# Expert-weight split schedule, batched Pool row bookkeeping, early fill-row store with grouped register loads, and activation-table preparation in the graph-attention MoE kernel

A Trainium2 kernel in raw Bass, reviewed for correctness before it was run.

## The reference

~~~python
import numpy as np
import jax
import jax.numpy as jnp
def _softmax(x, axis=-1):
    return jax.nn.softmax(x, axis=axis)
def _gelu(x):
    return jax.nn.gelu(x, approximate=True)
def _silu(x):
    return jax.nn.silu(x)
def _sigmoid(x):
    return jax.nn.sigmoid(x)
def _layernorm(x, axis=-1, eps=1e-05):
    m = jnp.mean(x, axis=axis, keepdims=True)
    v = jnp.var(x, axis=axis, keepdims=True)
    return (x - m) / jnp.sqrt(v + eps)
def _scatter_add(tgt, idx, src, axis=0):
    return tgt.at[idx].add(src)
def _segment_sum(src, seg, n):
    return jax.ops.segment_sum(src, seg, n)
kernel_name = 'mk_adj_ffn_d1_adj_r2_cf4da2'
def setup_inputs(seed: int=0):
    np.random.seed(seed)
    _w = jnp.asarray
    def _rec_inputs():
        import jax
        import jax.numpy as jnp
        _gk = jax.random.key(seed)
        x = -0.000929 + 1 * jax.random.normal(jax.random.fold_in(_gk, 1), (64, 128, 128), jnp.float32)
        _w = (1.0 + jnp.arange(128, dtype=jnp.float32)) ** (-0.5)
        _w = _w / _w.mean()
        _pij = jnp.clip(0.125 * _w[:, None] * _w[None, :], 0.0, 1.0)
        _a = jax.random.uniform(jax.random.fold_in(_gk, 2), (64, 128, 128)) < _pij
        _a = jnp.logical_or(_a, jnp.eye(128, dtype=bool))
        _af = _a.astype(jnp.float32)
        adj = _af
        return (x, adj)
    x, adj = _rec_inputs()
    def _L0_gnn_setup():
        import jax, jax.numpy as jnp
        import numpy as np
        B, N = (1, 2048)
        D_IN, D_OUT, H = (128, 128, 8)
        HD = D_OUT // H
        NEG = -9000000000000000.0
        def _xavier(key, shape):
            lim = np.sqrt(6.0 / (shape[0] + shape[1])).astype(np.float32)
            return jax.random.uniform(key, shape, jnp.float32, -lim, lim)
        key = jax.random.key(seed)
        ks = jax.random.split(key, 8)
        x = jax.random.normal(ks[0], (B, N, D_IN), jnp.float32)
        adj = (jax.random.uniform(ks[1], (B, N, N)) < 0.05).astype(jnp.float32)
        idx = jnp.arange(N)
        adj = adj.at[:, idx, idx].set(1.0)
        Wq = _xavier(ks[2], (D_IN, D_OUT))
        bq = jnp.zeros((D_OUT,), jnp.float32)
        Wk = _xavier(ks[3], (D_IN, D_OUT))
        bk = jnp.zeros((D_OUT,), jnp.float32)
        Wv = _xavier(ks[4], (D_IN, D_OUT))
        bv = jnp.zeros((D_OUT,), jnp.float32)
        Wo = _xavier(ks[5], (D_OUT, D_OUT))
        bo = jnp.zeros((D_OUT,), jnp.float32)
        return dict(x=x, adj=adj, Wq=Wq, bq=bq, Wk=Wk, bk=bk, Wv=Wv, bv=bv, Wo=Wo, bo=bo)
    _L0_gnn_all = _L0_gnn_setup()
    _L0_gnn_in = {k: v for k, v in _L0_gnn_all.items() if k in ('Wq', 'bq', 'Wk', 'bk', 'Wv', 'bv', 'Wo', 'bo')}
    del _L0_gnn_all
    def _L0_ffn_setup():
        import jax, jax.numpy as jnp
        import numpy as np
        D_MODEL = 128
        N_EXPERTS = 16
        HIDDEN = 256
        SCALE = 0.02
        key = jax.random.key(seed)
        ks = jax.random.split(key, 5)
        x = jax.random.normal(ks[0], (4, 4096, D_MODEL), dtype=jnp.float32)
        gate_w = jax.random.normal(ks[1], (D_MODEL, N_EXPERTS), dtype=jnp.float32) * SCALE
        gate_b = jnp.zeros((N_EXPERTS,), dtype=jnp.float32)
        w1 = jax.random.normal(ks[2], (N_EXPERTS, D_MODEL, HIDDEN), dtype=jnp.float32) * SCALE
        w2 = jax.random.normal(ks[3], (N_EXPERTS, D_MODEL, HIDDEN), dtype=jnp.float32) * SCALE
        w3 = jax.random.normal(ks[4], (N_EXPERTS, HIDDEN, D_MODEL), dtype=jnp.float32) * SCALE
        return {'x': x, 'gate_w': gate_w, 'gate_b': gate_b, 'w1': w1, 'w2': w2, 'w3': w3}
    _L0_ffn_all = _L0_ffn_setup()
    _L0_ffn_in = {k: v for k, v in _L0_ffn_all.items() if k in ('gate_w', 'gate_b', 'w1', 'w2', 'w3')}
    del _L0_ffn_all
    return {'x': x, 'adj': adj, 'L0_gnn_Wq': _L0_gnn_in['Wq'], 'L0_gnn_bq': _L0_gnn_in['bq'], 'L0_gnn_Wk': _L0_gnn_in['Wk'], 'L0_gnn_bk': _L0_gnn_in['bk'], 'L0_gnn_Wv': _L0_gnn_in['Wv'], 'L0_gnn_bv': _L0_gnn_in['bv'], 'L0_gnn_Wo': _L0_gnn_in['Wo'], 'L0_gnn_bo': _L0_gnn_in['bo'], 'L0_ffn_gate_w': _L0_ffn_in['gate_w'], 'L0_ffn_gate_b': _L0_ffn_in['gate_b'], 'L0_ffn_w1': _L0_ffn_in['w1'], 'L0_ffn_w2': _L0_ffn_in['w2'], 'L0_ffn_w3': _L0_ffn_in['w3']}
def reference(x, adj, L0_gnn_Wq, L0_gnn_bq, L0_gnn_Wk, L0_gnn_bk, L0_gnn_Wv, L0_gnn_bv, L0_gnn_Wo, L0_gnn_bo, L0_ffn_gate_w, L0_ffn_gate_b, L0_ffn_w1, L0_ffn_w2, L0_ffn_w3):
    import jax
    import jax.numpy as jnp
    def _L0_gnn_ref(x, adj, Wq, bq, Wk, bk, Wv, bv, Wo, bo):
        import jax, jax.numpy as jnp
        import numpy as np
        B, N = (1, 2048)
        D_IN, D_OUT, H = (128, 128, 8)
        HD = D_OUT // H
        NEG = -9000000000000000.0
        def _xavier(key, shape):
            lim = np.sqrt(6.0 / (shape[0] + shape[1])).astype(np.float32)
            return jax.random.uniform(key, shape, jnp.float32, -lim, lim)
        b, n, _ = x.shape
        def split_heads(t):
            return t.reshape(b, n, H, HD).transpose(0, 2, 1, 3)
        q = split_heads(x @ Wq + bq)
        k = split_heads(x @ Wk + bk)
        v = split_heads(x @ Wv + bv)
        scores = jnp.einsum('bhqd,bhkd->bhqk', q, k) / np.float32(np.sqrt(HD))
        scores = jnp.where(adj[:, None, :, :] > 0, scores, jnp.float32(NEG))
        attn = jax.nn.softmax(scores, axis=-1)
        out = jnp.einsum('bhqk,bhkd->bhqd', attn, v)
        out = out.transpose(0, 2, 1, 3).reshape(b, n, D_OUT)
        return out @ Wo + bo
    def _L0_ffn_ref(x, gate_w, gate_b, w1, w2, w3):
        import jax, jax.numpy as jnp
        import numpy as np
        D_MODEL = 128
        N_EXPERTS = 16
        HIDDEN = 256
        SCALE = 0.02
        n_experts = w1.shape[0]
        logits = jnp.einsum('bsd,de->bse', x, gate_w) + gate_b
        probs = jax.nn.softmax(logits, axis=-1)
        top_probs, top_idx = jax.lax.top_k(probs, 2)
        top_probs = top_probs / jnp.sum(top_probs, axis=-1, keepdims=True)
        dispatch = jnp.sum(jax.nn.one_hot(top_idx, n_experts, dtype=x.dtype) * top_probs[..., None], axis=-2)
        h1 = jnp.einsum('bsd,edh->bseh', x, w1)
        h2 = jnp.einsum('bsd,edh->bseh', x, w2)
        hidden = jax.nn.silu(h1) * h2
        expert_out = jnp.einsum('bseh,eho->bseo', hidden, w3)
        return jnp.einsum('bseo,bse->bso', expert_out, dispatch)
    x = x + _L0_gnn_ref(_layernorm(x, axis=-1), adj, L0_gnn_Wq, L0_gnn_bq, L0_gnn_Wk, L0_gnn_bk, L0_gnn_Wv, L0_gnn_bv, L0_gnn_Wo, L0_gnn_bo)
    x = x + _L0_ffn_ref(_layernorm(x, axis=-1), L0_ffn_gate_w, L0_ffn_gate_b, L0_ffn_w1, L0_ffn_w2, L0_ffn_w3)
    return x
_drawn_inputs = setup_inputs
def setup_inputs(seed=0):
    import zlib
    import numpy as np
    out = dict(_drawn_inputs(seed))
    spreads = {'L0_gnn_bq': (0.0, 0.295),
     'L0_gnn_bk': (0.0, 0.8),
     'L0_gnn_bv': (0.0, 0.1),
     'L0_gnn_bo': (0.0, 0.1),
     'L0_ffn_gate_b': (0.0, 0.8)}
    factors = {'L0_ffn_gate_w': 8.0, 'L0_ffn_w1': 8.0, 'L0_ffn_w2': 8.0, 'L0_ffn_w3': 8.0}
    for name, (base, spread) in spreads.items():
        noise = np.random.default_rng([zlib.crc32(name.encode()), seed]).standard_normal(out[name].shape)
        drawn = base * np.exp(spread * noise) if base else spread * noise
        out[name] = jnp.asarray(drawn.astype(out[name].dtype))
    for name, factor in factors.items():
        out[name] = (out[name] * factor).astype(out[name].dtype)
    return out
~~~

## The kernel before

This version passed the check below.

Parts that the change does not touch are left out, as marked.

~~~python
from contextlib import ExitStack
import concourse.bass as bass
from concourse import mybir
F32 = mybir.dt.float32
F32R = mybir.dt.float32r
BF16 = mybir.dt.bfloat16
I32 = mybir.dt.int32
U32 = mybir.dt.uint32
ALU = mybir.AluOpType
ACT = mybir.ActivationFunctionType
AX = mybir.AxisListType
P = 128
EPS = 1e-5
NEG = -9000000000000000.0
QUAD = 4
def static(v):
    return isinstance(v, int)
def wait(eng, sem, count):
    if not static(count) or count > 0:
        eng.wait_ge(sem, count)
def graph_attention_moe(nc, x, adj, wq, bq, wk, bk, wv, bv, wo, bo, gate_w, gate_b, w1, w2, w3, out):
    G, N, D = x.shape
    E, _, HID = w1.shape
    HEADS = 8
    HD = D // HEADS
    assert N == P and D == P and HID == 2 * P and HD == 16 and G % QUAD == 0
    QSCALE = float(HD) ** -0.5
    TOKENS = G * N
    TOPK = 2
    REGION = TOKENS + P
    ROW = D + 2
    NT_MAX = TOPK * TOKENS // P + E - 1
    RING = 16
    NT = -(-NT_MAX // RING) * RING
    FILL_ROW = E * REGION
    UP, DOWN = 2 * HID, 2 * D
    CHUNK = 4
    PAIRS = 8
    LAG = 4
    TILE_LOOP = RING + LAG
    NCHUNK = G // CHUNK
    X_FIRST = min(3 * CHUNK, G)
    STATS, APPLY, XT, QKV = 5, 4, 3, 2
    T_FIRST = -STATS
    T_LOOP = 14
    T_LOOP_END = T_LOOP + (G - STATS - T_LOOP) // QUAD * QUAD
    T_LAST = G - QUAD + 13
    assert T_LOOP_END > T_LOOP
    PIECE = 128
    PIECES = E * UP // PIECE
    SPLIT_FIRST = T_LAST + 1 - PIECES
    assert E * UP == G * N and UP == 2 * DOWN and X_FIRST - 2 <= SPLIT_FIRST < T_LOOP and T_LOOP_END <= T_LAST
    xs = nc.dram_tensor("slots", (E * REGION + P, ROW), F32, kind="Internal").ap()
    ys = nc.dram_tensor("expert_rows", (TOPK * TOKENS, D), F32, kind="Internal").ap()
    with ExitStack() as ctx:
        def sb(name, shape, dt=F32):
            return ctx.enter_context(nc.sbuf_tensor(name, shape, dt))
        def sem(name):
            return ctx.enter_context(nc.semaphore(name))
        bank = [ctx.enter_context(nc.psum_tensor(f"bank{i}", [P, 512], F32)) for i in range(8)]
        score_bank, pt_bank, misc_bank = bank[0:4], bank[4:6], bank[6:8]
        with ExitStack() as first_use:
            adj_all = first_use.enter_context(nc.sbuf_tensor("adj_all", [P, G * N], F32))
            w12_sb = first_use.enter_context(nc.sbuf_tensor("w12_sb", [P, E * UP], F32))
        w12_hi, w12_lo = sb("w12_hi", [P, E * UP], F32R), sb("w12_lo", [P, E * UP], F32R)
        w3_sb = sb("w3_sb", [P, E * DOWN])
        no_edge = sb("no_edge", [P, G * N], BF16)
        x_all = sb("x_all", [P, G * D])
# ... lines 69 to 143 left out
        def cols(tensor, g, width=D):
            return tensor[:, g * width:(g + 1) * width] if static(g) else tensor[:, bass.ds(g * width, width)]
        def kept_at(g):
            return x2n_kept[:, g % 16, :] if static(g) else x2n_kept[:, bass.ds(g % 16, 1), :].squeeze(1)
        def live(g):
            return not static(g) or 0 <= g < G
        def upto(count, most=G):
            return min(count, most) if static(count) else count
        def run_steps(eng, step):
            for t in range(T_FIRST, T_LOOP):
                step(t, t % QUAD)
            with eng.Fori(T_LOOP, T_LOOP_END - QUAD + 1, QUAD) as t:
                for k in range(QUAD):
                    step(t + k, (T_LOOP + k) % QUAD)
            for t in range(T_LOOP_END, T_LAST + 1):
                step(t, t % QUAD)
        def run_tiles(eng, tile_step):
            first, last = -2, NT + 3
            start = TILE_LOOP
            end = start + (NT - 2 - start) // RING * RING
            for t in range(first, start):
                tile_step(t, t % RING)
            with eng.Fori(start, end - RING + 1, RING) as t:
                for k in range(RING):
                    tile_step(t + k, (start + k) % RING)
            for t in range(end, last):
                tile_step(t, t % RING)
        def piece_of(t):
            i = t - SPLIT_FIRST
            if static(i):
                return slice(i * PIECE, (i + 1) * PIECE) if i >= 0 else None
            return bass.ds(i * PIECE, PIECE)
        SCATTER_STEPS = {3: (11, (0,)), 0: (12, (1,)), 1: (13, (2, 3)), 2: (0, ())}
        def quad_of(t, offset):
            if static(t):
                q = (t - offset) // QUAD
                return q if 0 <= q < G // QUAD else None
            return t
        def quad_count(t, offset, each=1):
            if static(t):
                return each * ((t - offset) // QUAD + 1)
            return (t - (offset - QUAD)) * each // QUAD if each % QUAD else (t - (offset - QUAD)) * (each // QUAD)
        block = ctx.enter_context(nc.Block())
        @block.sync
        def _(sp):
            x_v = x.rearrange("g n d -> n g d")
            adj_v = adj.rearrange("g n m -> n g m")
            xa = x_all[:, :].rearrange("p (g d) -> p g d", d=D)
            aa = adj_all[:, :].rearrange("p (g d) -> p g d", d=N)
            sp.dma_start(xa[:, 0:X_FIRST, :], x_v[:, 0:X_FIRST, :]).then_inc(s["x_first_loaded"], 16)
            for dst, src in ((wq_sb, wq), (wk_sb, wk), (wv_sb, wv), (wo_sb, wo), (gw_sb, gate_w)):
                sp.dma_start(dst[:, :], src).then_inc(s["small_loaded"], 16)
            for j, src in ((0, bq), (1, bk), (2, bv)):
                sp.dma_start(bqkv[:, j:j + 1], src.rearrange("(p a) -> p a", a=1)).then_inc(s["small_loaded"], 16)
            for dst, src in ((bo_bc, bo), (gb_bc, gate_b)):
                sp.dma_start(dst[:, :], src.rearrange("(a d) -> a d", a=1).to_broadcast([P, dst.shape[1]])
                             ).then_inc(s["small_loaded"], 16)
            sp.dma_start(aa[:, 0:X_FIRST, :], adj_v[:, 0:X_FIRST, :]).then_inc(s["adj_first_loaded"], 16)
            sp.dma_start(xa[:, X_FIRST:G, :], x_v[:, X_FIRST:G, :]).then_inc(s["x_rest_loaded"], 16)
            sp.dma_start(aa[:, X_FIRST:G, :], adj_v[:, X_FIRST:G, :]).then_inc(s["adj_rest_loaded"], 16)
            w12_v = w12_sb[:, :].rearrange("p (e n) -> p e n", e=E)
            sp.dma_start(w12_v[:, :, 0:HID], w1.rearrange("e d h -> d e h")).then_inc(s["experts_loaded"], 16)
            sp.dma_start(w12_v[:, :, HID:UP], w2.rearrange("e d h -> d e h")).then_inc(s["experts_loaded"], 16)
            w3_v = w3_sb[:, :].rearrange("p (e n) -> p e n", e=E)
            for c in range(2):
                sp.dma_start(w3_v[:, :, c * D:(c + 1) * D],
                             w3[:, c * P:(c + 1) * P, :].rearrange("e p o -> p e o")).then_inc(s["experts_loaded"], 16)
            sp.wait_ge(s["free_i_done"], 1)
            for e in range(E):
                first = sp.value_load(next_free_i[0:1, e:e + 1], min_val=e * REGION, max_val=e * REGION + TOKENS)
                sp.dma_start(xs[bass.ds(first, P), :], fill[:, :]).then_inc(s["regions_filled"], 16)
            sp.dma_start(xs[FILL_ROW:FILL_ROW + P, :], fill[:, :]).then_inc(s["regions_filled"], 16)
            for u in range(QUAD):
                sp.wait_ge(scattered[u], 16 * TOPK * (G // QUAD))
            sp.wait_ge(s["regions_filled"], 16 * (E + 1))
            sp.wait_ge(s["table_done"], 2)
            def load_tile(t, u, first_lap):
                if not first_lap:
                    wait_apart(sp, tile_scattered[u], t - u)
                row = sp.value_load(row_at[0:1, bass.ds(t, 1)], min_val=0, max_val=FILL_ROW)
                sp.dma_start(tile_in[:, u, :], xs[bass.ds(row, P), :]).then_inc(tile_loaded[u], 16)
            for t in range(RING):
                load_tile(t, t, True)
            with sp.Fori(RING, NT - RING + 1, RING) as t:
                for k in range(RING):
                    load_tile(t + k, k, False)
            for u in range(RING):
                sp.wait_ge(tile_scattered[u], 16 * (NT // RING))
            ys_v = ys[0:TOPK * TOKENS, :].rearrange("(c g p k) d -> c p g (k d)", g=CHUNK, p=P, k=TOPK)
            out_v = out.rearrange("(c g) n d -> c n g d", g=CHUNK)
            for c in range(min(PAIRS, NCHUNK)):
                sp.dma_start(pair_rows[:, c % PAIRS], ys_v[c]).then_inc(pair_loaded[c % PAIRS], 16)
            for c in range(NCHUNK):
                sp.wait_ge(s["out_done"], c + 1)
                if c + PAIRS < NCHUNK:
                    sp.dma_start(pair_rows[:, c % PAIRS], ys_v[c + PAIRS]).then_inc(pair_loaded[c % PAIRS], 16)
                sp.dma_start(out_v[c], xa[:, c * CHUNK:(c + 1) * CHUNK, :]).then_inc(s["sum_done"], 16)
            sp.wait_ge(s["sum_done"], 16 * NCHUNK)
        @block.gpsimd
        def _(pool):
# ... lines 244 to 259 left out
            g_.iota(dest[:, :, :], [[TOPK * P, QUAD], [1, TOPK]], base=0, channel_multiplier=TOPK,
                    allow_small_or_imprecise_dtypes=True).then_inc(s["const_zeroed"], 1)
            pool.wait_ge(s["const_zeroed"], 1)
            g_.affine_select(out=ident[:, :], in_=ident[:, :], compare_op=ALU.not_equal, fill=1.0, base=0,
                             pattern=[[-1, P]], channel_multiplier=1)
            g_.affine_select(out=before_bf[:, :], in_=before_bf[:, :], compare_op=ALU.is_gt, fill=0.0, base=0,
                             pattern=[[1, P]], channel_multiplier=-1)
            g_.affine_select(out=upto16[:, :], in_=upto16[:, :], compare_op=ALU.is_ge, fill=0.0, base=0,
                             pattern=[[1, E]], channel_multiplier=-1)
            g_.iota(fill[:, D + 1:D + 2].bitcast(I32), [[1, 1]], base=TOPK * TOKENS, channel_multiplier=1)
            g_.tensor_scalar(region_base[:, :], region_base[:, :], float(P), None, ALU.mult)
            g_.affine_select(out=head_of[:, :], in_=head_of[:, :], compare_op=ALU.is_ge, fill=0.0, base=0,
                             pattern=[[-HD, HEADS]], channel_multiplier=1).then_inc(s["const_zeroed"], 1)
            pool.wait_ge(s["const_zeroed"], 2)
            g_.affine_select(out=head_of[:, :], in_=head_of[:, :], compare_op=ALU.is_ge, fill=0.0, base=HD - 1,
                             pattern=[[HD, HEADS]], channel_multiplier=-1).then_inc(s["const_made"], 1)
            pool.wait_ge(s["bias_done"], 1)
            def step(t, k):
                if live(t + STATS) or live(t - 2):
                    b = (k + 1) % 2
                    if live(t + STATS):
                        wait_apart(pool, s["mv1_done"], t + STATS + 1)
                    if live(t - 2):
                        wait_apart(pool, s["mv2_done"], t - 1)
                    g_.tensor_scalar(var_eps[:, b, :], mean_var[:, b, :, 1], EPS, None, ALU.add
                                     ).then_inc(s["eps_done"], 1)
                    wait_apart(pool, s["eps_done"], t - T_FIRST + 1)
                    g_.tensor_tensor(rstd[:, b, :], var_eps[:, b, :], neg_half[:, :], ALU.pow
                                     ).then_inc(s["rstd_done"], 1)
                g = t + XT
                if live(g):
                    pool.wait_ge(s["xn_done"], g + 1)
                    g_.tensor_tensor(cols(x_all, g), cols(x_all, g), bo_bc[:, :], ALU.add).then_inc(s["x_bo_done"], 1)
                offset, us = SCATTER_STEPS[k]
                if us and quad_of(t, offset) is not None:
                    if k == 3:
                        pool.wait_ge(s["gates_done"], quad_count(t, offset))
                        pool.wait_ge(s["slot_done"], quad_count(t, offset))
                    for u in us:
                        wait_apart(pool, scattered[u], quad_count(t, offset + QUAD, 16 * TOPK))
                        g = t - offset + u if static(t) else t + (u - offset)
                        g_.tensor_copy(rows[:, u, :, D], gates[:, u, :])
                        g_.tensor_copy(rows[:, u, :, D + 1].bitcast(I32), dest[:, u, :])
                        g_.tensor_copy(slot_out[:, u, :], slot[:, u, :]).then_inc(s["rows_made"], 1)
                        wait_apart(pool, s["rows_made"], g + 1)
                        g_.tensor_scalar(dest[:, u, :], dest[:, u, :], float(QUAD * P * TOPK), None, ALU.add
                                         ).then_inc(s["dest_done"], 1)
                        wait_apart(pool, s["row_data"], g + 1)
                        for c in range(TOPK):
                            g_.indirect_dma_start(
                                out=xs, out_offset=bass.IndirectOffsetOnAxis(ap=slot_out[:, u, c:c + 1], axis=0),
                                in_=rows[:, u, c, :], in_offset=None,
                                bounds_check=FILL_ROW - 1, oob_is_err=False).then_inc(scattered[u], 16)
                        wait_apart(pool, s["dest_done"], g + 1)
            run_steps(pool, step)
            def scatter_tile(t, u):
                wait_apart(pool, s["tile_out_done"], t + 1)
                g_.indirect_dma_start(
                    out=ys, out_offset=bass.IndirectOffsetOnAxis(ap=tile_in[:, u, D + 1:D + 2].bitcast(I32), axis=0),
                    in_=tile_out[:, u, :], in_offset=None,
                    bounds_check=TOPK * TOKENS - 1, oob_is_err=False).then_inc(tile_scattered[u], 16)
            with pool.Fori(0, NT - RING + 1, RING) as t:
                for u in range(RING):
                    scatter_tile(t + u, u)
        @block.vector
        def _(dve):
            v = nc.vector
            dve.wait_ge(s["const_made"], 1)
            v.memset(q_pairs[:, :, :, :], 0.0)
            v.tensor_reduce(parity[:, :], head_of[:, :].rearrange("p (j a) -> p a j", a=2), AX.X, ALU.add
                            ).then_inc(s["parity_done"], 1)
            v.tensor_scalar(neg_ident[:, :], ident[:, :], NEG, None, ALU.mult)
# ... lines 332 to 337 left out
            dve.wait_ge(s["bias_psum"], 1)
            v.tensor_tensor(bo_bc[:, :], misc_bank[0][:, 0:D], bo_bc[:, :], ALU.add).then_inc(s["bias_done"], 1)
            dve.wait_ge(s["x_first_loaded"], 16)
            def mark_absent(first, last):
                v.tensor_scalar(no_edge[:, first * N:last * N], adj_all[:, first * N:last * N], 0.0, None, ALU.is_le
                                ).then_inc(s["mask_done"], 1)
            def route_top2(t):
                wait_apart(dve, s["logit_done"], t - 4)
                for u in range(QUAD):
                    v.max(top_val[:, u, :], logits[:, u, :]).then_inc(s["top_val_done"], 1)
                for u in range(QUAD):
                    wait_apart(dve, s["top_val_done"], t - 8 + u + 1)
                    v.max_index(top_idx[:, u, :], top_val[:, u, :], logits[:, u, :]).then_inc(s["top_idx_done"], 1)
                v.tensor_tensor(gap[:, :], top_val[:, :, 1], top_val[:, :, 0], ALU.subtract).then_inc(s["gap_done"], 1)
            def route_onehot(t):
                dve.wait_ge(s["top_idx_done"], t - 5)
                v.tensor_copy(top_f[:, :].rearrange("p (u c) -> p u c", c=TOPK), top_idx[:, :, 0:TOPK]
                              ).then_inc(s["top_f_done"], 1)
                dve.wait_ge(s["top_f_done"], quad_count(t, 9))
                v.tensor_tensor(onehot[:, :, :, :].rearrange("p u c e -> p (u c) e"),
                                expert_iota[:, :].unsqueeze(1).to_broadcast([P, QUAD * TOPK, E]),
                                top_f[:, :].unsqueeze(2).to_broadcast([P, QUAD * TOPK, E]), ALU.is_equal
                                ).then_inc(s["onehot_done"], 1)
                dve.wait_ge(s["onehot_done"], quad_count(t, 9))
                v.tensor_tensor(chosen[:, :, :], onehot[:, :, 0, :], onehot[:, :, 1, :], ALU.add
                                ).then_inc(s["chosen_done"], 1)
            def route_slots(t, misc):
                q = quad_count(t, 10)
                rank = misc[:, 256:256 + (QUAD + 1) * E].rearrange("p (u e) -> p u e", e=E)
                dve.wait_ge(s["rank_psum"], q)
                wait(dve, s["free_done"], quad_count(t, 10 + QUAD))
                v.tensor_tensor(place[:, :, :], rank[:, 0:QUAD, :],
                                next_free[:, :].unsqueeze(1).to_broadcast([P, QUAD, E]), ALU.add
                                ).then_inc(s["place_done"], 1)
                dve.wait_ge(s["place_done"], q)
                v.tensor_tensor(next_free[:, :], rank[:, QUAD, :], next_free[:, :], ALU.add).then_inc(s["free_done"], 1)
                for c in range(TOPK):
                    hot = v.tensor_tensor(place_hot[:, :, c, :], onehot[:, :, c, :], place[:, :, :], ALU.mult)
                hot.then_inc(s["place_hot_done"], 1)
                dve.wait_ge(s["place_hot_done"], q)
                wait(dve, s["rows_made"], (q - 1) * QUAD if static(q) else t - 10)
                with nc.allow_low_precision(reason="whole numbers below 2^24, exact in float32 and int32"):
                    v.tensor_reduce(slot[:, :, :].rearrange("p u c -> p (u c)"),
                                    place_hot[:, :, :, :].rearrange("p u c e -> p (u c) e"), AX.X, ALU.add
                                    ).then_inc(s["slot_done"], 1)
                dve.wait_ge(s["gap_exp_done"], q)
                v.tensor_scalar(gap_den[:, :], gap_exp[:, :], 1.0, None, ALU.add).then_inc(s["gap_den_done"], 1)
                dve.wait_ge(s["gap_den_done"], q)
                v.reciprocal(gates[:, :, 0], gap_den[:, :]).then_inc(s["gate1_done"], 1)
                dve.wait_ge(s["gate1_done"], q)
                v.tensor_tensor(gates[:, :, 1], gates[:, :, 0], gap_exp[:, :], ALU.mult).then_inc(s["gates_done"], 1)
            def split_lo(t):
                piece = piece_of(t)
                dve.wait_ge(s["w12_hi_done"], t - SPLIT_FIRST + 1)
                v.tensor_tensor(w12_lo[:, piece], w12_sb[:, piece], w12_hi[:, piece].bitcast(F32), ALU.subtract
                                ).then_inc(s["w12_lo_done"], 1)
            def step(t, k):
                m0, m1 = misc_bank[k % 2], misc_bank[(k + 1) % 2]
                if static(t) and t == X_FIRST - STATS:
                    dve.wait_ge(s["x_rest_loaded"], 16)
                if static(t) and t == -2:
                    dve.wait_ge(s["adj_first_loaded"], 16)
                    mark_absent(0, X_FIRST)
                if static(t) and t == X_FIRST - 2:
                    dve.wait_ge(s["adj_rest_loaded"], 16)
                    mark_absent(X_FIRST, G)
                def row_max(h):
                    dve.wait_ge(s["score_psum"], 2 * t + h + 1)
                    v.tensor_reduce(neg_max[:, k % 2, 4 * h:4 * h + 4],
                                    score_bank[2 * (k % 2) + h][:, :].rearrange("p (a n) -> p a n", a=4),
                                    AX.X, ALU.max, negate=True).then_inc(s["max_done"], 1)
                if live(t):
                    row_max(0)
# ... lines 411 to 432 left out
                if live(g):
                    dve.wait_ge(s["wo_psum"], g + 1)
                    dve.wait_ge(s["x_bo_done"], g + 1)
                    v.tensor_tensor(cols(x_all, g), m0[:, 0:D], cols(x_all, g), ALU.add).then_inc(s["x2_done"], 1)
                g = t + STATS
                if live(g):
# ... lines 439 to 450 left out
                if k == 0 and quad_of(t, 8) is not None:
                    if quad_of(t, 12) is not None:
                        dve.wait_ge(s["gap_exp_done"], quad_count(t, 12))
                    route_top2(t)
                if k == 1 and quad_of(t, 9) is not None:
                    route_onehot(t)
                g = t - 4
                if live(g):
# ... lines 459 to 462 left out
                    if k == 2 and quad_of(t, 10) is not None:
                        dve.wait_ge(s["rank_psum"], quad_count(t, 10))
                    v.tensor_tensor(logits[:, k, :], m1[:, P:P + E], gb_bc[:, :], ALU.add).then_inc(s["logit_done"], 1)
                g = t - 3
                if live(g):
                    dve.wait_ge(s["x2T_psum"], g + 1)
                    v.tensor_copy(x2T[:, :], m1[:, 0:P]).then_inc(s["x2T_done"], 1)
                if k == 2 and quad_of(t, 10) is not None:
                    route_slots(t, m1)
                g = t - 1
# ... lines 473 to 477 left out
                    wait(dve, s["oT_psum"], g)
                    v.tensor_tensor(o_norm[:, :].rearrange("p (h d) -> p h d", h=HEADS), o_ps[:, :, 0:HD],
                                    recip_sum[:, :].unsqueeze(2).to_broadcast([P, HEADS, HD]), ALU.mult
                                    ).then_inc(s["o_done"], 1)
                g = t - 2
                if live(g):
                    b = (k + 1) % 2
                    dve.wait_ge(s["rstd_done"], t - T_FIRST + 1)
                    wait(dve, s["x2T_psum"], g - 3)
                    wait(dve, s["x2n_kept"], g - 3)
                    v.tensor_scalar(x2n[:, (k + 2) % 4, :], cols(x_all, g), mean_var[:, b, 1, 0:1], rstd[:, b, 1:2],
                                    ALU.subtract, ALU.mult).then_inc(s["x2n_done"], 1)
                if piece_of(t - 1) is not None:
                    split_lo(t - 1)
            run_steps(dve, step)
            split_lo(T_LAST)
            dve.wait_ge(s["free_done"], G // QUAD)
            v.tensor_copy(next_free_i[:, :], next_free[:, :]).then_inc(s["free_i_done"], 1)
            v.tensor_tensor(counts[:, :], next_free[:, :], region_base[:, :], ALU.subtract).then_inc(s["counts_done"], 1)
            dve.wait_ge(s["counts_psum"], 1)
            v.tensor_scalar(ntiles_a[:, :], misc_bank[0][0:E, 0:1], float(P - 1), None, ALU.add).then_inc(s["nt_a"], 1)
            dve.wait_ge(s["nt_a"], 1)
            v.tensor_scalar(ntiles_i[:, :], ntiles_a[:, :], P.bit_length() - 1, None, ALU.arith_shift_right
                            ).then_inc(s["nt_i"], 1)
            dve.wait_ge(s["nt_i"], 1)
            v.tensor_copy(ntiles[:, :], ntiles_i[:, :]).then_inc(s["nt_f"], 1)
            dve.wait_ge(s["nt_f"], 1)
            v.tensor_scalar(jump[:, :], ntiles[:, :], -float(P), float(REGION), ALU.mult, ALU.add
                            ).then_inc(s["jump_done"], 1)
            dve.wait_ge(s["upto_psum"], 1)
            v.tensor_copy(tiles_upto[:, :], misc_bank[1][0:E, 0:1]).then_inc(s["upto_done"], 1)
# ... lines 509 to 511 left out
            dve.wait_ge(s["table_psum"], 1)
            v.tensor_scalar(expert_f[:, :], misc_bank[0][0:1, 0:NT], float(E - 1), None, ALU.min)
            v.tensor_tensor(row_f[:, :], misc_bank[1][0:1, 0:NT], tile_row0[:, :], ALU.add).then_inc(s["table_f"], 1)
            dve.wait_ge(s["table_f"], 1)
            v.tensor_scalar(w_at[:, :], expert_f[:, :], float(DOWN), None, ALU.mult).then_inc(s["table_done"], 1)
            v.tensor_scalar(row_at[:, :], row_f[:, :], float(FILL_ROW), None, ALU.min).then_inc(s["table_done"], 1)
            def tile_step(t, k):
                g = t + 1
                if not static(g) or 0 <= g < NT:
                    b = (k + 1) % 2
                    dve.wait_ge(s["tile_T_hi_done"], g + 1)
# ... lines 523 to 538 left out
            for c in range(NCHUNK):
                xc = x_all[:, c * CHUNK * D:(c + 1) * CHUNK * D].rearrange("p (g d) -> p g d", d=D)
                dve.wait_ge(pair_loaded[c % PAIRS], 16 * (c // PAIRS + 1))
                v.tensor_tensor(pair_sum[:, c % 2], pair_rows[:, c % PAIRS, :, 0:D], pair_rows[:, c % PAIRS, :, D:2 * D],
                                ALU.add).then_inc(s["table_f"], 1)
                dve.wait_ge(s["table_f"], c + 2)
                v.tensor_tensor(xc, xc, pair_sum[:, c % 2], ALU.add).then_inc(s["out_done"], 1)
        @block.scalar
        def _(act):
            a = nc.scalar
            act.wait_ge(s["const_dve"], 1)
            def step(t, k):
# ... lines 551 to 583 left out
                if us and quad_of(t, offset) is not None:
                    for u in us:
                        g = t - offset + u if static(t) else t + (u - offset)
                        act.wait_ge(s["x2n_kept"], g + 1)
                        if not static(g) or g >= QUAD:
                            act.wait_ge(scattered[u], quad_count(t, offset + QUAD, 16 * TOPK))
                        a.copy(rows[:, u, :, 0:D], kept_at(g).unsqueeze(1).to_broadcast([P, TOPK, D])
                               ).then_inc(s["row_data"], 1)
                if k == 1 and quad_of(t, 9) is not None:
                    q = quad_count(t, 9)
                    act.wait_ge(s["gap_done"], q)
                    wait(act, s["gates_done"], quad_count(t, 9 + QUAD))
                    a.activation(gap_exp[:, :], gap[:, :], ACT.Exp).then_inc(s["gap_exp_done"], 1)
                piece = piece_of(t)
                if piece is not None:
# ... lines 599 to 615 left out
            def tile_step(t, k):
                g = t + 1
                if not static(g) or 0 <= g < NT:
                    b = (k + 1) % 2
                    act.wait_ge(s["tile_T_psum"], g + 1)
                    wait(act, s["gemm1_psum"], g - 1)
                    a.copy(tile_T_hi[:, b, :], bank[6 + b][:, 0:P]).then_inc(s["tile_T_hi_done"], 1)
                if not static(t) or 0 <= t < NT:
                    b = k % 2
                    act.wait_ge(s["gemm1_psum"], t + 1)
                    wait(act, s["hidden_done"], t - 1)
                    a.activation(silu[:, b, :], bank[b][:, 0:HID], ACT.Silu).then_inc(s["silu_done"], 1)
                g = t - 3
                if not static(g) or 0 <= g < NT:
                    u = (k - 3) % RING
                    act.wait_ge(s["gemm2_psum"], g + 1)
                    if not static(g) or g >= RING:
                        act.wait_ge(tile_scattered[u], g - u)
                    a.activation(tile_out[:, u, :], bank[4 + (k + 1) % 2][:, 0:D], ACT.Copy,
                                 scale=tile_in[:, u, D:D + 1]).then_inc(s["tile_out_done"], 1)
            run_tiles(act, tile_step)
        @block.tensor
        def _(pe):
            mm, tr = nc.tensor.matmul, nc.tensor.transpose
            pe.wait_ge(s["const_dve"], 1)
            mm(misc_bank[0][:, 0:D], bv_cols[:, :], wo_sb[:, :], start=True, stop=True).then_inc(s["bias_psum"], 1)
            pe.wait_ge(s["bias_done"], 1)
            def step(t, k):
                m0, m1 = misc_bank[k % 2], misc_bank[(k + 1) % 2]
                def scores(h):
                    wait(pe, s["exp_done"], 2 * (t - 2) + h + 1)
                    at = score_bank[2 * (k % 2) + h]
                    mm(at[:, :].rearrange("p (a n) -> p a n", a=4), neg_ident[:, :],
                       cols(no_edge, t).unsqueeze(1).to_broadcast([P, 4, P]), start=True, stop=False)
                    for j in range(2):
                        last = mm(at[:, 2 * j * P:2 * (j + 1) * P], q_pairs[:, k % 2, 2 * h + j, :],
                                  k_parity[:, k % 2, :, :].rearrange("p a n -> p (a n)"), start=False, stop=(j == 1))
                    last.then_inc(s["score_psum"], 1)
                def transpose_probs(h):
                    g = t - 1
                    pe.wait_ge(s["exp_done"], 2 * g + h + 1)
                    wait(pe, s["pt1_done" if h else "pt0_done"], g)
                    for i in range(4):
                        last = tr(pt_bank[h][:, i * P:(i + 1) * P], probs[:, (k + 1) % 2, 4 * h + i, :], ident[:, :])
                    last.then_inc(s["pt_psum"], 1)
                def weigh_values(h):
                    g = t - 1
                    pe.wait_ge(s["pt1_done" if h else "pt0_done"], g + 1)
                    for head in range(4 * h, 4 * h + 4):
                        last = mm(m0[:, head * (HD + 1):(head + 1) * (HD + 1)], probsT[:, head, :],
                                  v_aug[:, (k + 3) % 4, head, :], start=True, stop=True)
                    last.then_inc(s["pv_psum"], 1)
                if live(t):
                    pe.wait_ge(s["q_spread"], t + 1)
                    if static(t):
                        pe.wait_ge(s["mask_done"], 1 if t < X_FIRST else 2)
                    scores(0)
                g = t - 2
# ... lines 674 to 711 left out
                if k == 2 and quad_of(t, 10) is not None:
                    pe.wait_ge(s["chosen_done"], quad_count(t, 10))
                    for u in range(QUAD + 1):
                        at = m1[:, 256 + u * E:256 + (u + 1) * E]
# ... lines 716 to 727 left out
                if live(g):
# ... lines 729 to 731 left out
                    wait(pe, s["logit_done"], t - 3)
                    if k == 2 and quad_of(t, 10) is not None:
                        pe.wait_ge(s["free_done"], quad_count(t, 10))
                    mm(m1[:, 0:P], wq_sb[:, :], xnT[:, b, :], start=True, stop=True)
                    mm(m1[:, P:2 * P], wk_sb[:, :], xnT[:, b, :], start=True, stop=True)
# ... lines 737 to 742 left out
            pe.wait_ge(s["passed_done"], 1)
            pe.wait_ge(s["jump_done"], 1)
            mm(misc_bank[0][0:1, 0:NT], one[0:E, :], passed[:, :], start=True, stop=True)
            mm(misc_bank[1][0:1, 0:NT], jump[:, :], passed[:, :], start=True, stop=True).then_inc(s["table_psum"], 1)
            pe.wait_ge(s["table_done"], 2)
            pe.wait_ge(s["experts_loaded"], 16 * 4)
            column_regs = [pe.alloc_register(f"columns{i}") for i in range(LAG + RING)]
            def load_columns(t):
                count = min(LAG + RING, NT - (t - LAG)) if static(t) else LAG + RING
                at = slice(t - LAG, t - LAG + count) if static(t) else bass.ds(t - LAG, count)
                pe.load(column_regs[0:count], w_at[0:1, at])
            def columns(i):
                return pe.snap(column_regs[i], min_val=0, max_val=(E - 1) * DOWN)
            def due(g):
                return not static(g) or 0 <= g < NT
            pe.wait_ge(s["w12_lo_done"], PIECES)
            def tile_step(t, k):
                i = (k - TILE_LOOP) % RING + LAG
                if static(t) and t < TILE_LOOP:
                    i = t
                    if t == 0:
                        load_columns(LAG)
                elif i == LAG:
                    load_columns(t)
                if due(t):
                    b = k % 2
                    col = columns(i)
                    pe.wait_ge(s["tile_T_hi_done"], t + 1)
                    wait(pe, s["hidden_done"], t - 1)
                    mm(bank[b][:, :], tile_T_hi[:, b, :], w12_hi[:, bass.ds(2 * col, UP)],
                       start=True, stop=False)
                    mm(bank[b][:, :], tile_T_hi[:, b, :], w12_lo[:, bass.ds(2 * col, UP)],
                       start=False, stop=False)
                    pe.wait_ge(s["tile_T_lo_done"], t + 1)
                    mm(bank[b][:, :], tile_T_lo[:, b, :], w12_hi[:, bass.ds(2 * col, UP)],
                       start=False, stop=True).then_inc(s["gemm1_psum"], 1)
                g = t - 3
                if due(g):
# ... lines 781 to 783 left out
                    for c in range(2):
                        last = mm(bank[4 + b][:, 0:D], hiddenT[:, b, c * P:(c + 1) * P],
                                  w3_sb[:, bass.ds(col + c * D, D)], start=(c == 0), stop=(c == 1))
                    last.then_inc(s["gemm2_psum"], 1)
                g = t + 2
# ... lines 789 to 802 left out
_INS = ["x", "adj", "L0_gnn_Wq", "L0_gnn_bq", "L0_gnn_Wk", "L0_gnn_bk", "L0_gnn_Wv", "L0_gnn_bv", "L0_gnn_Wo",
        "L0_gnn_bo", "L0_ffn_gate_w", "L0_ffn_gate_b", "L0_ffn_w1", "L0_ffn_w2", "L0_ffn_w3"]
def kernel(**inputs):
# ... lines 806 to 810 left out
    for name in _INS:
        a = np.ascontiguousarray(inputs[name])
        arrays[f"in_{name}"] = a
        args.append(nc.dram_tensor(f"in_{name}", a.shape, mybir.dt.from_np(a.dtype), kind="ExternalInput").ap())
    out = nc.dram_tensor("out", arrays["in_x"].shape, F32, kind="ExternalOutput").ap()
# ... lines 816 to 819 left out
~~~

## The change

The change shortens the gap between the attention phase and the expert-tile phase. The high/low weight split finishes earlier by taking double-width pieces after the main loop. Pool prepares gates, destinations and slots once per quad of graphs instead of once per graph. SP stores the constant fill row early and loads all sixteen region ends in one register load, and ScalarE runs one small Silu on idle buffers so that the Silu table is resident before the first expert tile.

~~~diff
--- before.py
+++ after.py
@@ -45,12 +45,13 @@
     T_LOOP = 14
     T_LOOP_END = T_LOOP + (G - STATS - T_LOOP) // QUAD * QUAD
     T_LAST = G - QUAD + 13
     assert T_LOOP_END > T_LOOP
-    PIECE = 128
-    PIECES = E * UP // PIECE
-    SPLIT_FIRST = T_LAST + 1 - PIECES
-    assert E * UP == G * N and UP == 2 * DOWN and X_FIRST - 2 <= SPLIT_FIRST < T_LOOP and T_LOOP_END <= T_LAST
+    PIECE = E * UP // 64
+    SPLIT_FIRST = X_FIRST - 2
+    SPLIT_STEPS = T_LOOP_END - SPLIT_FIRST + (E * UP - (T_LOOP_END - SPLIT_FIRST) * PIECE) // (2 * PIECE)
+    assert E * UP == G * N and UP == 2 * DOWN and SPLIT_FIRST < T_LOOP and SPLIT_FIRST + SPLIT_STEPS < T_LAST
+    assert (T_LOOP_END - SPLIT_FIRST) % 2 == 0
     xs = nc.dram_tensor("slots", (E * REGION + P, ROW), F32, kind="Internal").ap()
     ys = nc.dram_tensor("expert_rows", (TOPK * TOKENS, D), F32, kind="Internal").ap()
     with ExitStack() as ctx:
         def sb(name, shape, dt=F32):
@@ -169,11 +170,13 @@
             for t in range(end, last):
                 tile_step(t, t % RING)
         def piece_of(t):
             i = t - SPLIT_FIRST
-            if static(i):
-                return slice(i * PIECE, (i + 1) * PIECE) if i >= 0 else None
-            return bass.ds(i * PIECE, PIECE)
+            if not static(i):
+                return bass.ds(i * PIECE, PIECE)
+            late = max(t - T_LOOP_END, 0)
+            first = (i + late) * PIECE
+            return slice(first, first + (2 if t >= T_LOOP_END else 1) * PIECE) if 0 <= i < SPLIT_STEPS else None
         SCATTER_STEPS = {3: (11, (0,)), 0: (12, (1,)), 1: (13, (2, 3)), 2: (0, ())}
         def quad_of(t, offset):
             if static(t):
                 q = (t - offset) // QUAD
@@ -207,13 +210,16 @@
             w3_v = w3_sb[:, :].rearrange("p (e n) -> p e n", e=E)
             for c in range(2):
                 sp.dma_start(w3_v[:, :, c * D:(c + 1) * D],
                              w3[:, c * P:(c + 1) * P, :].rearrange("e p o -> p e o")).then_inc(s["experts_loaded"], 16)
+            sp.wait_ge(s["const_made"], 1)
+            sp.dma_start(xs[FILL_ROW:FILL_ROW + P, :], fill[:, :]).then_inc(s["regions_filled"], 16)
             sp.wait_ge(s["free_i_done"], 1)
+            behind = [sp.alloc_register(f"behind{e}") for e in range(E)]
+            sp.load(behind, next_free_i[0:1, 0:E])
             for e in range(E):
-                first = sp.value_load(next_free_i[0:1, e:e + 1], min_val=e * REGION, max_val=e * REGION + TOKENS)
+                first = sp.snap(behind[e], min_val=e * REGION, max_val=e * REGION + TOKENS)
                 sp.dma_start(xs[bass.ds(first, P), :], fill[:, :]).then_inc(s["regions_filled"], 16)
-            sp.dma_start(xs[FILL_ROW:FILL_ROW + P, :], fill[:, :]).then_inc(s["regions_filled"], 16)
             for u in range(QUAD):
                 sp.wait_ge(scattered[u], 16 * TOPK * (G // QUAD))
             sp.wait_ge(s["regions_filled"], 16 * (E + 1))
             sp.wait_ge(s["table_done"], 2)
@@ -290,28 +296,30 @@
                 if live(g):
                     pool.wait_ge(s["xn_done"], g + 1)
                     g_.tensor_tensor(cols(x_all, g), cols(x_all, g), bo_bc[:, :], ALU.add).then_inc(s["x_bo_done"], 1)
                 offset, us = SCATTER_STEPS[k]
+                if k == 3 and quad_of(t, offset) is not None:
+                    q = quad_count(t, offset)
+                    pool.wait_ge(s["gates_done"], q)
+                    pool.wait_ge(s["slot_done"], q)
+                    for u in range(QUAD):
+                        wait_apart(pool, scattered[u], quad_count(t, offset + QUAD, 16 * TOPK))
+                    wait_apart(pool, s["dest_done"], quad_count(t, offset + QUAD))
+                    g_.tensor_copy(rows[:, :, :, D], gates[:, :, :])
+                    g_.tensor_copy(rows[:, :, :, D + 1].bitcast(I32), dest[:, :, :])
+                    g_.tensor_copy(slot_out[:, :, :], slot[:, :, :]).then_inc(s["rows_made"], 1)
+                    wait_apart(pool, s["rows_made"], q)
+                    g_.tensor_scalar(dest[:, :, :], dest[:, :, :], float(QUAD * P * TOPK), None, ALU.add
+                                     ).then_inc(s["dest_done"], 1)
                 if us and quad_of(t, offset) is not None:
-                    if k == 3:
-                        pool.wait_ge(s["gates_done"], quad_count(t, offset))
-                        pool.wait_ge(s["slot_done"], quad_count(t, offset))
                     for u in us:
-                        wait_apart(pool, scattered[u], quad_count(t, offset + QUAD, 16 * TOPK))
                         g = t - offset + u if static(t) else t + (u - offset)
-                        g_.tensor_copy(rows[:, u, :, D], gates[:, u, :])
-                        g_.tensor_copy(rows[:, u, :, D + 1].bitcast(I32), dest[:, u, :])
-                        g_.tensor_copy(slot_out[:, u, :], slot[:, u, :]).then_inc(s["rows_made"], 1)
-                        wait_apart(pool, s["rows_made"], g + 1)
-                        g_.tensor_scalar(dest[:, u, :], dest[:, u, :], float(QUAD * P * TOPK), None, ALU.add
-                                         ).then_inc(s["dest_done"], 1)
                         wait_apart(pool, s["row_data"], g + 1)
                         for c in range(TOPK):
                             g_.indirect_dma_start(
                                 out=xs, out_offset=bass.IndirectOffsetOnAxis(ap=slot_out[:, u, c:c + 1], axis=0),
                                 in_=rows[:, u, c, :], in_offset=None,
                                 bounds_check=FILL_ROW - 1, oob_is_err=False).then_inc(scattered[u], 16)
-                        wait_apart(pool, s["dest_done"], g + 1)
             run_steps(pool, step)
             def scatter_tile(t, u):
                 wait_apart(pool, s["tile_out_done"], t + 1)
                 g_.indirect_dma_start(
@@ -374,9 +382,9 @@
                 for c in range(TOPK):
                     hot = v.tensor_tensor(place_hot[:, :, c, :], onehot[:, :, c, :], place[:, :, :], ALU.mult)
                 hot.then_inc(s["place_hot_done"], 1)
                 dve.wait_ge(s["place_hot_done"], q)
-                wait(dve, s["rows_made"], (q - 1) * QUAD if static(q) else t - 10)
+                wait(dve, s["rows_made"], quad_count(t, 10 + QUAD))
                 with nc.allow_low_precision(reason="whole numbers below 2^24, exact in float32 and int32"):
                     v.tensor_reduce(slot[:, :, :].rearrange("p u c -> p (u c)"),
                                     place_hot[:, :, :, :].rearrange("p u c e -> p (u c) e"), AX.X, ALU.add
                                     ).then_inc(s["slot_done"], 1)
@@ -489,9 +497,8 @@
                                     ALU.subtract, ALU.mult).then_inc(s["x2n_done"], 1)
                 if piece_of(t - 1) is not None:
                     split_lo(t - 1)
             run_steps(dve, step)
-            split_lo(T_LAST)
             dve.wait_ge(s["free_done"], G // QUAD)
             v.tensor_copy(next_free_i[:, :], next_free[:, :]).then_inc(s["free_i_done"], 1)
             v.tensor_tensor(counts[:, :], next_free[:, :], region_base[:, :], ALU.subtract).then_inc(s["counts_done"], 1)
             dve.wait_ge(s["counts_psum"], 1)
@@ -632,8 +639,9 @@
                     if not static(g) or g >= RING:
                         act.wait_ge(tile_scattered[u], g - u)
                     a.activation(tile_out[:, u, :], bank[4 + (k + 1) % 2][:, 0:D], ACT.Copy,
                                  scale=tile_in[:, u, D:D + 1]).then_inc(s["tile_out_done"], 1)
+            a.activation(gap_exp[:, :], gap[:, :], ACT.Silu)
             run_tiles(act, tile_step)
         @block.tensor
         def _(pe):
             mm, tr = nc.tensor.matmul, nc.tensor.transpose
@@ -754,9 +762,9 @@
             def columns(i):
                 return pe.snap(column_regs[i], min_val=0, max_val=(E - 1) * DOWN)
             def due(g):
                 return not static(g) or 0 <= g < NT
-            pe.wait_ge(s["w12_lo_done"], PIECES)
+            pe.wait_ge(s["w12_lo_done"], SPLIT_STEPS)
             def tile_step(t, k):
                 i = (k - TILE_LOOP) % RING + LAG
                 if static(t) and t < TILE_LOOP:
                     i = t
~~~

## The check

The check is the build for the chip, then a run in the instruction-level simulator with its race detector on. The run must end, and the outputs must be finite and agree with the reference within bounds. The ways it can end:

A. it passes
B. a data race: two accesses to the same memory (SBUF, PSUM or DRAM) that nothing orders, a PSUM bank conflict among them
C. a semaphore race: a wait that different increments can meet, or an increment or clear that is not ordered with a wait and can change what the wait sees
D. deadlock or hang: instructions wait on each other for ever, whether the build finds the cycle, the simulator stops, or the run times out
E. NaN or inf turns up in an output or on the way
F. wrong values: finite, but they differ from the reference by more than the check allows
G. a read of memory that was never written or still holds another tile's data, or an access out of bounds
H. the build refuses the kernel: no space, an operand or instruction that the hardware rules do not allow, or a check of the builder such as low-precision accumulation
I. the chip stops the program with an error

## The review, before the run

**Weight split.**
- With G=64, `T_LOOP_END` is 58 and `SPLIT_FIRST` is 10, as before. `SPLIT_STEPS` is 48 + (8192 − 6144)/256 = 56.
- Steps 10..57 take 128 columns each. Steps 58..65 start at (i+late)·128: 48·128, 50·128, …, 62·128, each 256 wide, ending at 8192. There is no gap and no overlap.
- DVE runs `split_lo(t - 1)` through t=66, so dropping `split_lo(T_LAST)` is right.
- `w12_lo_done` reaches 56 and PE waits for `SPLIT_STEPS`. The wait `t - SPLIT_FIRST + 1` on `w12_hi_done` still matches one increment per step.
- The first write of `w12_hi` is no earlier than before, so its reuse of the adjacency storage is unchanged.

**Pool quad batching.**
- `rows_made` and `dest_done` now count quads. At t=11, q=1 and the previous-quad counts are 0. At t=15 the waits are `scattered[u]` ≥ 32 and `dest_done` ≥ 1. The dynamic forms (t−11)·8, (t−11)//4 and (t−7)//4 give the same numbers.
- All four `scattered[u]` waits precede the rewrite of `rows` and `slot_out`, so the previous quad's DMAs have finished reading.
- `wait_apart(pool, s["rows_made"], q)` orders the copies before the `dest` update and before every scatter of the quad. That includes u=1..3, which are issued in the next two steps.
- DVE's wait before rewriting `slot` and `gates` is now (t−10)//4. That is 1 at t=14, met by Pool's t=11, so there is no cycle.
- ScalarE writes columns 0:D of `rows` and Pool writes D and D+1, so the bytes are disjoint.

**SP.**
- `fill` is complete before `const_made`.
- The early store to `FILL_ROW` lies above the scatters' bound `FILL_ROW - 1`.
- `regions_filled` still totals 16·17.
- The 16-register `sp.load` follows `free_i_done` and copies the PE pattern, which loads 20. Ranges passed to `snap` are unchanged.

**The table warm-up: least trust.** ScalarE now executes `a.activation(gap_exp[:, :], gap[:, :], ACT.Silu)` just before `run_tiles(act, tile_step)`. It writes a live buffer.
- The last real writer is the Exp at t=69, with `gap_exp_done` = 16.
- DVE reads that value in `route_slots` at t=70, first in `v.tensor_scalar(gap_den[:, :], gap_exp[:, :], 1.0, ...)`. It reads it again in `v.tensor_tensor(gates[:, :, 1], gates[:, :, 0], gap_exp[:, :], ALU.mult)`, which raises `gates_done` to 16.

In the loop, the overwrite of `gap_exp` is guarded by `wait(act, s["gates_done"], quad_count(t, 9 + QUAD))`. At t=69 that wait asks only for 15. The new instruction needs `gates_done` ≥ 16 and has no wait.

ScalarE's later visible waits do not supply the order:
- The row copies at t=71..73 wait on `x2n_kept` for g=60..63, which ScalarE's own copies raise by t=66.
- They also wait on `scattered[u]` ≥ 32·15, which is the quad before the last. Those scatters follow `gates_done` ≥ 15 only.
- The wait on `gap_done` = 16 refers to DVE's t=68, before the read in question.
- The split pieces on ScalarE now end at t=65.

The write and the two DVE reads are therefore unordered. The engines are separate instruction streams ordered only by semaphores (the Trainium skill, "Trainium Architecture — The Big Picture"). If the Silu lands early, the last quad's gates use silu(gap) in place of exp(gap). Even with favourable timing, the race detector should report the pair. Rereading `gap` is safe, since nothing writes it after t=68.

The remaining doubt is the omitted tail of the ScalarE step code. A wait there on late DVE work would close the hole, but the earlier version had no visible need for one.

**Shapes and numerics.** The [P, 4, 2] strided copies match `gates`, `dest` and `slot`. Arithmetic is unchanged.

Chances: A 0.20, B 0.69, C 0.02, D 0.02, E 0.01, F 0.02, G 0.01, H 0.03, I 0.00.

Forecast: B

## The result

The version failed with a data race.

~~~text
RaceCondition: Single-core race (core 0)
WRITE(gap_exp) without proper synchronization with prior op READ(gap_exp) which is DVE instruction #1538, but this WRITE is only synchronized with DVE instructions through #1527.
Prior Instruction I-3090 : DVE TensorTensor wait:S[gate1_done]>=16 out=[dt.float32@gates_set+1:[[8, 128], [2, 4]]] in=[dt.float32@gates_set:[[8, 128], [2, 4]], dt.float32@gap_exp_set:[[4, 128], [1, 4]]] op=AluOpType.mult  update:S[gates_done]++1
Current Instruction I-4611 : ACT Activation out=[dt.float32@gap_exp_set:[[4, 128], [1, 4]]] in=[dt.float32@gap_set:[[4, 128], [1, 4]], 0, 1, 0] func=ActivationFunctionType.Silu 
~~~

## The repair

A later version passed the same check. Against the failing version:

~~~diff
--- before.py
+++ after.py
@@ -634,18 +634,19 @@
                     a.activation(silu[:, b, :], bank[b][:, 0:HID], ACT.Silu).then_inc(s["silu_done"], 1)
                 g = t - 3
                 if not static(g) or 0 <= g < NT:
                     u = (k - 3) % RING
                     act.wait_ge(s["gemm2_psum"], g + 1)
                     if not static(g) or g >= RING:
                         act.wait_ge(tile_scattered[u], g - u)
                     a.activation(tile_out[:, u, :], bank[4 + (k + 1) % 2][:, 0:D], ACT.Copy,
                                  scale=tile_in[:, u, D:D + 1]).then_inc(s["tile_out_done"], 1)
+            act.wait_ge(s["gates_done"], G // QUAD)
             a.activation(gap_exp[:, :], gap[:, :], ACT.Silu)
             run_tiles(act, tile_step)
         @block.tensor
         def _(pe):
             mm, tr = nc.tensor.matmul, nc.tensor.transpose
             pe.wait_ge(s["const_dve"], 1)
             mm(misc_bank[0][:, 0:D], bv_cols[:, :], wo_sb[:, :], start=True, stop=True).then_inc(s["bias_psum"], 1)
             pe.wait_ge(s["bias_done"], 1)
             def step(t, k):
~~~

## Why

**The fault.** The change adds one ScalarE instruction just before `run_tiles(act, tile_step)`:

`a.activation(gap_exp[:, :], gap[:, :], ACT.Silu)`

Its result is not meant to be used, but its destination is in use. `gap_exp` carries exp(gap) of the current quad from ScalarE to VectorE, and no wait for the last quad's reads stands in front of the new write.

**The last quad, counted out.** G is 64 and QUAD is 4, so there are 16 quads and `T_LAST` is 73.
- At t=69, ScalarE writes the last exp(gap), and `gap_exp_done` becomes 16. Before it, `wait(act, s["gates_done"], quad_count(t, 9 + QUAD))` asks for (69−13)/4+1 = 15. That protects the reads of the quad before.
- At t=70, VectorE runs `route_slots` with q = (70−10)/4+1 = 16. It reads `gap_exp` once for `gap_den`. It reads it again in `v.tensor_tensor(gates[:, :, 1], gates[:, :, 0], gap_exp[:, :], ALU.mult)`, which raises `gates_done` to 16.
- The Silu then overwrites `gap_exp`. It needs `gates_done` ≥ 16, and the highest value this wait line ever asked of ScalarE is 15.

**The message.** It names exactly this pair. The prior instruction is the VectorE multiply that carries `wait:S[gate1_done]>=16` and updates `gates_done`, so it is the last quad's. The current instruction is the ScalarE activation with `func=ActivationFunctionType.Silu`. The write is ordered with VectorE "through #1527", and the read is #1538.

The report does not name the earlier `gap_den` read. Between it and the multiply lie only the reciprocal and two waits, so its number is above #1527 under any count of waits. It was therefore unordered too.

**The repair.** One line does the work:

`act.wait_ge(s["gates_done"], G // QUAD)`

`G // QUAD` is 16, and `gates_done` rises once per quad, on the last instruction that reads `gap_exp`. The 16th increment therefore means that the last reader has finished. The `gap_den` read is covered as well, because the multiply waits for `gate1_done` and the reciprocal before it waits for `gap_den_done`.

This is a real cure and does not merely quiet the checker. The overwrite now waits on the completion of the last read of the old value, which is the rule the loop already kept for each earlier quad.

The wait makes no cycle, since the version with it passed. The `gap_exp_done` that VectorE needs for quad 16 is raised by ScalarE at t=69, ahead of the new wait.

**What has nothing to do with it.** The repair leaves every other changed line alone, and that version passed. The new split schedule, Pool's quad batching, the early fill-row store, the grouped register load and the new count on `rows_made` therefore did not cause this failure.

Sending the Silu's output to a buffer that no other engine reads or writes would also remove the conflict (not run).

**Not settled.** The detector objects to missing order and not to values, so no run shows whether a gate was in fact wrong. Which ScalarE wait gives the order up to #1527 is not proved by the lines printed. If each wait rides on the instruction after it and the omitted lines add nothing, eleven back from #1538 is the `gap` subtract of t=68, whose `gap_done` ScalarE awaits at t=69.

## On a chip

It can do harm. Engines run their own instruction streams and only semaphores order them (the Trainium skill, "Trainium Architecture — The Big Picture"), so an early Silu would put silu(gap) in place of exp(gap) in one or both reads and give the tokens of the last four graphs wrong gates with no error. How often a chip's timing would let that happen is not shown.

## The review in hindsight

The review named the fault and the letter. The deciding step was to treat the warm-up as a write to a live buffer, although its result is thrown away, and then to ask which semaphore value guards the last read. It worked the loop's own guard out with the last quad's number: "At t=69 that wait asks only for 15. The new instruction needs `gates_done` ≥ 16 and has no wait."

It then closed the other routes by which ScalarE might have been ordered behind VectorE's t=70: the row copies, the `scattered[u]` waits, `gap_done` and the split pieces. It kept a doubt for the omitted tail of the ScalarE step. The tool's "only synchronized with DVE instructions through #1527" settles that doubt, because no wait there reached the read.

The repair is the wait the review asked for. The parts it marked safe are unchanged in the version that passed.

## What to carry to other kernels

An instruction issued only for a side effect, such as bringing an activation table in, still writes its output, so list the readers and writers of that output as for any other write. When such a write follows a loop, the loop's reuse guard may leave the last round or rounds uncovered, as it left the last quad here: compute the guard's final value and compare it with the count that the last reader raises. Engines are ordered only by semaphores, so a buffer that looks idle in program order can still be in use on another engine.
